# A change to a kernel

A Trainium2 kernel in raw Bass. Each change is traced through the code before it is run; then its result is given, and at the end why.

## The inputs

From the reference program:

~~~python
kernel_name = 'mk_early_fusion_embed_d4_tok_img256_r4_bb0d10'
~~~

The reference program's inputs, by name, type and shape:

~~~text
x: float32 [128, 1, 224, 224]
x_txt: int32 [128, 128]
L0_tok_W: float32 [7, 64]
L0_tok_b: float32 [64]
L0_txt_emb: float32 [12500, 64]
L0_attn_Wq: float32 [64, 64]
L0_attn_Wk: float32 [64, 64]
L0_attn_Wv: float32 [64, 64]
L0_ffn_gate_w: float32 [64, 16]
L0_ffn_gate_b: float32 [16]
L0_ffn_w1: float32 [16, 64, 128]
L0_ffn_b1: float32 [16, 128]
L0_ffn_w2: float32 [16, 128, 64]
L0_ffn_b2: float32 [16, 64]
L0_ffn_gamma: float32 [64]
L0_ffn_beta: float32 [64]
L1_attn_Wqkv: float32 [64, 192]
L1_attn_Wout: float32 [64, 64]
L1_attn_bout: float32 [64]
L1_attn_gamma: float32 [64]
L1_attn_beta: float32 [64]
L1_ffn_route_id: int32 [64]
L1_ffn_Wi: float32 [128, 64]
L1_ffn_bi: float32 [128]
L1_ffn_Wr: float32 [2, 16, 128, 128]
L1_ffn_br: float32 [2, 16, 128]
L1_ffn_Ws: float32 [2, 1, 128, 128]
L1_ffn_bs: float32 [2, 1, 128]
L1_ffn_Wo: float32 [64, 128]
L1_ffn_bo: float32 [64]
L2_attn_Wq: float32 [64, 64]
L2_attn_Wk: float32 [64, 64]
L2_attn_Wv: float32 [64, 64]
L2_ffn_router_w1: float32 [64, 32]
L2_ffn_router_b1: float32 [32]
L2_ffn_router_w2: float32 [32, 6]
L2_ffn_router_b2: float32 [6]
L2_ffn_expert_w1: float32 [6, 64, 64]
L2_ffn_expert_b1: float32 [6, 64]
L2_ffn_expert_w2: float32 [6, 64, 64]
L2_ffn_expert_b2: float32 [6, 64]
L2_ffn_expert_w3: float32 [6, 64, 64]
L2_ffn_expert_b3: float32 [6, 64]
L3_attn_Wq: float32 [64, 64]
L3_attn_bq: float32 [64]
L3_attn_Wk: float32 [64, 64]
L3_attn_bk: float32 [64]
L3_attn_Wv: float32 [64, 64]
L3_attn_bv: float32 [64]
L3_attn_Wo: float32 [64, 64]
L3_attn_bo: float32 [64]
L3_ffn_router_w: float32 [32, 64]
L3_ffn_router_b: float32 [32]
L3_ffn_W1: float32 [32, 64, 16]
L3_ffn_b1: float32 [32, 16]
L3_ffn_W2: float32 [32, 16, 64]
L3_ffn_b2: float32 [32, 64]
~~~

## The kernel

This version passes the check below. Parts that the changes do not touch are left out, as marked.

~~~python
from contextlib import ExitStack
import numpy as np
import concourse.bass as bass
from concourse import mybir
F32 = mybir.dt.float32
BF16 = mybir.dt.bfloat16
I32 = mybir.dt.int32
ALU = mybir.AluOpType
ACT = mybir.ActivationFunctionType
X = mybir.AxisListType.X
P = 128
BATCH, T, D = 128, 192, 64
IMG, TI, TT = 224, 64, 128
HALF = IMG // 2
VOCAB, TAPS = 12500, 5
QN = 2 * T
E0, F0 = 16, 128
E1, F1 = 16, 128
E2, R2 = 6, 32
E3, F3 = 32, 16
HEADS3 = 4
BIG = 1e30
# ... lines 23 to 29 stand in the diff
          ("a1_wq", P), ("a1_wk", P), ("a1_wv", P), ("a1_wo", 8 * P), ("a1_heads", P), ("a1_head", 8),
# ... lines 31 to 37 stand in the diff
          ("a3_wo", P), ("a3_bo", 1), ("a3_heads", 2 * HEADS3),
          ("f3_rw", 2 * D), ("f3_rb", 6 * E3), ("f3_rank", 6 * E3),
          ("f3_w1", 4 * P), ("f3_b1", 4), ("f3_shut", 4 * P), ("f3_w2", 4 * D), ("f3_b2", P)]
def columns(pack):
    at, where = 0, {}
    for name, n in pack:
        where[name] = (at, n)
        at += n
    return where, at
class Chip:
    def __init__(self, nc, quads, hidden, psum, eps):
        self.nc, self.quads, self.hidden, self.psum, self.eps = nc, quads, hidden, psum, eps
        self.operand = {}
        self.semaphores = []
    def semaphore(self, name):
# ... lines 53 to 61 left out
    def bank(self, u, i):
        return self.psum[:, 4 * u + i, :]
    def h_quad(self, q):
        return self.hidden[:, bass.ds(q * QN, QN)]
    def loop(self, eng, body):
        body(0)
        if self.quads > 2:
            with eng.Fori(1, self.quads // 2) as it:
                body(it)
def embedding(chip, images, neighbours):
    nc, op = chip.nc, chip.operand
    group, side = 16, 8
    with ExitStack() as ctx:
        def sb(n, shape, dt=F32):
            return ctx.enter_context(nc.sbuf_tensor(f"emb_{n}", shape, dt))
        def sem(n):
            return chip.semaphore(f"emb_{n}")
# ... lines 79 to 83 left out
        indexed, pool_passed = sem("indexed"), sem("pool_passed")
# ... lines 85 to 92 left out
        def loop(eng, body):
            body(0)
            if chip.quads > 8:
                with eng.Fori(1, chip.quads // 8) as it:
                    body(it)
        def pairs_of(k):
            return chip.hidden[:, bass.ds(k * 8 * T, 8 * T)].rearrange("p (g t) -> p g t", t=T)
        def load(eng, it, half):
            for u in range(2):
                k = 2 * it + u
                if not first(it):
                    eng.wait_ge(rows_done, k - 1)
                some = images[bass.ds(k * group + 8 * half, 8), :, :, :]
                eng.dma_start(image[:, 2 * u + half, :, :],
                              some.rearrange("i o (p a) c -> p (i o) (a c)", a=2)).then_inc(loaded[2 * u + half], 16)
# ... lines 108 to 111 left out
        def _(pool):
            def body(it):
                for u in range(2):
# ... lines 115 to 117 left out
                    pool.sem_inc(pool_passed, 1)
# ... lines 119 to 177 left out
        def _(act):
            def body(it):
                lanes = [(u, 2 * it + u) for u in range(2)]
                load(act, it, 1)
                for u, k in lanes:
                    act.wait_ge(rows_done, k + 1)
                    nc.scalar.activation(by_row[:, u, :, :], chip.psum[0:HALF, 4 * u:4 * u + 2, :],
                                         ACT.Copy).then_inc(by_row_ready, 1)
                for u, k in lanes:
                    act.wait_ge(cols_done, k + 1)
                    nc.scalar.activation(maps[:, u, :, :, :].rearrange("p i r c -> p (i r c)"), chip.bank(u, 2)[0:32, :],
                                         ACT.Copy).then_inc(maps_ready, 1)
                for u, k in lanes:
                    act.wait_ge(weighed, 2 * k + 1)
                    nc.scalar.activation(pairs_of(k)[:, 0:4, TI:T],
                                         chip.bank(u, 3).rearrange("p (g t) -> p g t", t=TT),
                                         ACT.Copy).then_inc(text_act, 1)
            loop(act, body)
        @block.vector
        def _(dve):
            def body(it):
                lanes = [(u, 2 * it + u) for u in range(2)]
                for u, k in lanes:
                    dve.wait_ge(embedded, k + 1)
                    nc.vector.tensor_scalar(pairs_of(k)[:, :, 0:TI].rearrange("p g (r c) -> p g c r", c=side),
                                            chip.bank(u, 0).rearrange("p (c g r) -> p g c r", c=side, g=8),
                                            op["tok_b"], None, ALU.add).then_inc(image_placed, 1)
# ... lines 205 to 209 left out
class Norm:
    def __init__(self, chip, ctx, tag, bank=None):
        nc = chip.nc
        self.chip, self.bank = chip, bank or chip.bank
        self.square = ctx.enter_context(nc.sbuf_tensor(f"{tag}_square", [P, 2, QN], F32))
        self.log = ctx.enter_context(nc.sbuf_tensor(f"{tag}_log", [P, 2, QN], F32))
        self.rstd = ctx.enter_context(nc.sbuf_tensor(f"{tag}_rstd", [P, 2, QN], F32))
        self.centred = chip.semaphore(f"{tag}_centred")
        self.squared = chip.semaphore(f"{tag}_squared")
        self.averaged = chip.semaphore(f"{tag}_averaged")
        self.logged = chip.semaphore(f"{tag}_logged")
        self.rstd_ready = chip.semaphore(f"{tag}_rstd_ready")
        self.ready = chip.semaphore(f"{tag}_ready")
    def centre(self, u, source):
        c = self.chip
        c.nc.tensor.matmul(self.bank(u, 0)[:, 0:QN], c.operand["centre"], source,
                           start=True, stop=True).then_inc(self.centred, 1)
    def squares(self, act, u, q):
        act.wait_ge(self.centred, q + 1)
        self.chip.nc.scalar.activation(self.square[:, u, :], self.bank(u, 0)[:, 0:QN],
                                       ACT.Square).then_inc(self.squared, 1)
    def average(self, pe, u, q):
        c = self.chip
        pe.wait_ge(self.squared, q + 1)
        c.nc.tensor.matmul(self.bank(u, 1)[:, 0:QN], c.operand["mean"], self.square[:, u, :],
                           start=True, stop=True).then_inc(self.averaged, 1)
    def logs(self, act, u, q):
        act.wait_ge(self.averaged, q + 1)
        self.chip.nc.scalar.activation(self.log[:, u, :], self.bank(u, 1)[:, 0:QN], ACT.Ln,
                                       bias=self.chip.eps[:, 0:1]).then_inc(self.logged, 1)
    def powers(self, act, u, q):
        act.wait_ge(self.logged, q + 1)
        self.chip.nc.scalar.activation(self.rstd[:, u, :], self.log[:, u, :], ACT.Exp,
                                       scale=-0.5).then_inc(self.rstd_ready, 1)
    def scale(self, dve, u, q, out):
        dve.wait_ge(self.rstd_ready, q + 1)
        self.chip.nc.vector.tensor_tensor(out, self.bank(u, 0)[:, 0:QN], self.rstd[:, u, :],
                                          ALU.mult).then_inc(self.ready, 1)
def attention(chip, name, score_scale, value_scale):
    nc, op, ident = chip.nc, chip.operand, chip.operand["ident"]
    with ExitStack() as ctx:
        def sb(n, shape, dt=F32):
# ... lines 252 to 447 stand in the diff
        return a.unsqueeze(2).to_broadcast([P, groups, experts])
    source = scores
    for n, (best, hot) in enumerate(((w["best1"], w["hot1"]), (w["best2"], w["hot2"]))):
        step(nc.vector.tensor_reduce(best[:, :], source, X, ALU.max))
        wait()
        step(nc.vector.tensor_tensor(w["equal"][:, :, :], source, wide(best[:, :]), ALU.is_equal))
        wait()
        step(nc.vector.tensor_tensor(w["ranked"][:, :, :], w["equal"][:, :, :], rank, ALU.mult))
        wait()
        step(nc.vector.tensor_reduce(w["first"][:, :], w["ranked"][:, :, :], X, ALU.max))
        wait()
# ... lines 459 to 464 left out
def gates_of_two(chip, dve, step, wait, experts, w, gap_ready, ratio_ready, gates_ready, it, groups=12):
# ... lines 466 to 480 left out
    nc.vector.tensor_tensor(w["gate"][:, :, :], w["gate1"][:, :, :], w["ranked"][:, :, :],
                            ALU.add).then_inc(gates_ready, 1)
    dve.wait_ge(gates_ready, it + 1)
def experts0(chip):
    nc, op = chip.nc, chip.operand
    with ExitStack() as ctx:
        def sb(n, shape, dt=F32):
            return ctx.enter_context(nc.sbuf_tensor(f"f0_{n}", shape, dt))
        def sem(n):
            return chip.semaphore(f"f0_{n}")
        rows = 3 * 2 * E0
        norm = Norm(chip, ctx, "f0_norm", lambda u, i: chip.psum[:, 6 + i, :])
        post = Norm(chip, ctx, "f0_post", lambda u, i: chip.psum[:, 6 + i, :])
        xn = sb("xn", [P, 2, QN])
# ... lines 495 to 501 left out
        parts = sb("parts", [P, 3, 3, 2 * E0], BF16)
# ... lines 503 to 509 left out
        set_up, scored = sem("set_up"), sem("scored")
# ... lines 511 to 522 left out
        yg_ready, h_ready = sem("yg_ready"), sem("h_ready")
        def at_start(q):
            return isinstance(q, int) and q == 0
        def loop(eng, quad):
            def both(it, last):
                for u in range(2):
                    quad(u, 2 * it + u, not (last and u == 1))
# ... lines 530 to 538 left out
        def _(pe):
            def score(u, q):
                pe.wait_ge(norm.ready, q + 1)
                for j in range(3):
                    last = nc.tensor.matmul(chip.psum[:, 7, 2 * E0 * j:2 * E0 * (j + 1)],
                                            xn[:, u, j * P:(j + 1) * P], op["f0_gate_w"], start=True, stop=True)
                last.then_inc(scored, 1)
# ... lines 546 to 552 left out
            def hidden(u, q, e):
# ... lines 554 to 557 left out
                for b in range(2):
                    half = slice(64 * b, 64 * b + 64)
# ... lines 560 to 585 left out
            def quad(u, q, more):
# ... lines 587 to 619 left out
        def _(act):
# ... lines 621 to 628 left out
            def quad(u, q, more):
# ... lines 630 to 670 left out
            nc.vector.tensor_copy(ident_b[:, :], op["ident"]).then_inc(set_up, 1)
# ... lines 672 to 701 left out
            def finish(u, q):
                yield post.scale(dve, u, q, yn[:, u, :])
                dve.wait_ge(post.ready, q + 1)
                yield nc.vector.tensor_scalar(yg[:, u, :], yn[:, u, :], op["f0_gamma"], op["f0_beta"],
                                              ALU.mult, ALU.add).then_inc(yg_ready, 1)
                dve.wait_ge(yg_ready, q + 1)
                yield nc.vector.tensor_tensor(chip.h_quad(q), chip.h_quad(q), yg[:, u, :], ALU.add)
# ... lines 709 to 739 left out
            def quad(u, q, more):
                pool.wait_ge(base_ready, q + 1)
                for e in range(E0):
                    if e:
                        pool.wait_ge(added, E0 * q + e)
                    pool.wait_ge(share_ready[e], q + 1)
                    nc.gpsimd.tensor_tensor(y[:, u, :], y[:, u, :], share[:, e % 2, :], ALU.add).then_inc(added, 1)
            loop(pool, quad)
def linear_attention(chip):
    nc, op, ident = chip.nc, chip.operand, chip.operand["ident"]
    with ExitStack() as ctx:
        def sb(n, shape, dt=F32):
            return ctx.enter_context(nc.sbuf_tensor(f"a1_{n}", shape, dt))
        def sem(n):
            return chip.semaphore(f"a1_{n}")
        norm = Norm(chip, ctx, "a1_norm")
        post = Norm(chip, ctx, "a1_post")
        xn = sb("xn", [P, 2, QN])
        value = sb("value", [P, 2, QN])
        query = sb("query", [P, 2, 3, P])
        peak = sb("peak", [P, 2, 2])
        total = sb("total", [P, 2, 2])
        inverse = sb("inverse", [P, 2, 2])
# ... lines 763 to 771 left out
        cleared = sem("cleared")
        projected, value_ready, query_ready = sem("projected"), sem("value_ready"), sem("query_ready")
        peak_ready, key_ready, inverse_ready = sem("peak_ready"), sem("key_ready"), sem("inverse_ready")
# ... lines 775 to 777 left out
        mixed, y_ready, yg_ready = sem("mixed"), sem("y_ready"), sem("yg_ready")
# ... lines 779 to 920 left out
def routed(chip):
    nc, op = chip.nc, chip.operand
    with ExitStack() as ctx:
        def sb(n, shape, dt=F32):
            return ctx.enter_context(nc.sbuf_tensor(f"f1_{n}", shape, dt))
        def sem(n):
            return chip.semaphore(f"f1_{n}")
        norm = Norm(chip, ctx, "f1_norm")
        xn = sb("xn", [P, 2, QN])
        shared = sb("shared", [P, 2, F1])
        weight = sb("weight", [P, 2, 2, 2, F1])
        bias = sb("bias", [P, 2, 2, 2])
# ... lines 933 to 939 left out
        left, h_ready = sem("left"), sem("h_ready")
# ... lines 941 to 1049 left out
        def sb(n, shape, dt=F32):
            return ctx.enter_context(nc.sbuf_tensor(f"f2_{n}", shape, dt))
        def sem(n):
            return chip.semaphore(f"f2_{n}")
# ... lines 1054 to 1057 left out
        norm = Norm(chip, ctx, "f2_norm", lambda u, i: chip.psum[:, 6 + i, :])
        xn = sb("xn", [P, 2, 2, QN])
# ... lines 1060 to 1063 left out
        top, total, inverse = (sb(n, [P, 12]) for n in ("top", "total", "inverse"))
# ... lines 1065 to 1067 left out
        parts = sb("parts", [P, 6, 3, 2 * E2], BF16)
# ... lines 1069 to 1077 left out
        set_up, routed_done, router_ready, scored = sem("set_up"), sem("routed_done"), sem("router_ready"), sem("scored")
# ... lines 1079 to 1084 left out
        summed, h_ready = sem("summed"), sem("h_ready")
# ... lines 1086 to 1089 left out
            def turn(it, last):
                for parity in range(2):
                    body(2 * it + parity, parity, not (last and parity == 1))
# ... lines 1093 to 1112 left out
            def score(v, q):
                pe.wait_ge(router_ready, q + 1)
                for j in range(3):
                    at = 2 * E2 * (3 * v + j)
                    last = nc.tensor.matmul(chip.psum[:, 6, at:at + 2 * E2], router[:, v, j * P:(j + 1) * P],
                                            op["f2_rw2"][0:2 * R2, :], start=True, stop=True)
                last.then_inc(scored, 1)
# ... lines 1120 to 1271 left out
            nc.vector.tensor_copy(ident_b[:, :], op["ident"]).then_inc(set_up, 1)
# ... lines 1273 to 1369 left out
def heads_attention(chip):
    nc, op, ident = chip.nc, chip.operand, chip.operand["ident"]
    hd = D // HEADS3
    wide = HEADS3 * (P + hd) + 64
    with ExitStack() as ctx:
        def sb(n, shape, dt=F32):
            return ctx.enter_context(nc.sbuf_tensor(f"a3_{n}", shape, dt))
        def sem(n):
            return chip.semaphore(f"a3_{n}")
        square, centred, log, rstd = sb("square", [P, QN]), sb("centred", [P, QN]), sb("log", [P, QN]), sb("rstd", [P, QN])
        xn = sb("xn", [P, 2, QN])
# ... lines 1381 to 1383 left out
        value = sb("value", [P, 2, 2, wide])
        value_z = sb("value_z", [P, 2, 2, wide])
        peak = sb("peak", [P, 2, 3, 2])
        total = sb("total", [P, 2, 3, 2])
        inverse = sb("inverse", [P, 2, 3, 2])
        prob = sb("prob", [P, 2, 3, 2, T])
        even = sb("even", [P, 2, 3, 2, T])
        prob_t = sb("prob_t", [P, 2, 3, QN])
        mix_b = sb("mix_b", [P, QN], BF16)
        mix = sb("mix", [P, QN])
        cleared, pool_passed = sem("cleared"), sem("pool_passed")
        centre_done, centre_kept, average_done, log_ready, rstd_ready, xn_ready = (sem(n) for n in (
            "centre_done", "centre_kept", "average_done", "log_ready", "rstd_ready", "xn_ready"))
        query_done, query_ready, query_b_ready = sem("query_done"), sem("query_ready"), sem("query_b_ready")
        key_done, key_ready, value_done, value_ready = sem("key_done"), sem("key_ready"), sem("value_done"), sem("value_ready")
        heads = range(HEADS3)
        scored, peak_ready, exp_ready, inverse_ready, even_act, even_dve, prob_done, prob_act, prob_dve, mixed = (
            [sem(f"{n}{h}") for h in heads] for n in (
                "scored", "peak_ready", "exp_ready", "inverse_ready", "even_act", "even_dve", "prob_done",
                "prob_act", "prob_dve", "mixed"))
        mix_b_ready, mix_ready, left, h_ready = sem("mix_b_ready"), sem("mix_ready"), sem("left"), sem("h_ready")
        spare = chip.psum[:, 7, 0:QN]
        def scores_of(h):
            at = 3 * (h % 2)
            return chip.psum[:, at:at + 3, 0:QN].rearrange("p c (g t) -> p c g t", t=T)
# ... lines 1409 to 1418 left out
            def both(it, last):
                for u in range(2):
                    quad(u, 2 * it + u, not (last and u == 1), not last)
# ... lines 1422 to 1431 left out
            def centre(q):
                nc.tensor.matmul(spare, op["centre"], chip.h_quad(q), start=True, stop=True).then_inc(centre_done, 1)
            def average(q):
                pe.wait_ge(centre_kept, 2 * q + 2)
                nc.tensor.matmul(spare, op["mean"], square[:, :], start=True, stop=True).then_inc(average_done, 1)
# ... lines 1437 to 1442 left out
            def values(u, q):
                pe.wait_ge(key_ready, q + 1)
                for s in range(3):
                    last = nc.tensor.matmul(spare[:, s * P:(s + 1) * P], xn[:, u, s * P:(s + 1) * P],
                                            op["a3_wv"], start=True, stop=True)
                last.then_inc(value_done, 1)
# ... lines 1449 to 1545 left out
            def deviation(q):
                act.wait_ge(average_done, q + 1)
                nc.scalar.activation(log[:, :], spare, ACT.Ln, bias=chip.eps[:, 0:1]).then_inc(log_ready, 1)
                act.wait_ge(log_ready, q + 1)
                nc.scalar.activation(rstd[:, :], log[:, :], ACT.Exp, scale=-0.5).then_inc(rstd_ready, 1)
# ... lines 1551 to 1598 left out
            def normed(u, q):
                dve.wait_ge(rstd_ready, q + 1)
                nc.vector.tensor_tensor(xn[:, u, :], centred[:, :], rstd[:, :], ALU.mult).then_inc(xn_ready, 1)
# ... lines 1602 to 1624 left out
            def keep_turned(step):
                if step is None:
                    return
                u, q, h = step
                dve.wait_ge(prob_done[h], q + 1)
                before = earlier(u, q, h, 2)
                if before:
                    dve.wait_ge(mixed[before[2]], before[1] + 1)
                nc.vector.tensor_copy(prob_t[:, h % 2, 1, :], turned_of(h, 1)).then_inc(prob_dve[h], 1)
# ... lines 1634 to 1636 left out
            def finish(q):
                dve.wait_ge(left, q + 1)
                nc.vector.scalar_tensor_tensor(chip.h_quad(q), spare, op["a3_bo"],
                                               chip.h_quad(q), ALU.add, ALU.add).then_inc(h_ready, 1)
# ... lines 1641 to 1689 left out
            def quad(u, q, more, more2):
                if more:
                    spread_queries(1 - u, q + 1)
            spread_queries(0, 0)
            loop(pool, quad)
def experts3(chip):
    nc, op, ident = chip.nc, chip.operand, chip.operand["ident"]
    groups = E3 * F3 // P
    with ExitStack() as ctx:
        def sb(n, shape, dt=F32):
            return ctx.enter_context(nc.sbuf_tensor(f"f3_{n}", shape, dt))
        def sem(n):
            return chip.semaphore(f"f3_{n}")
        norm = Norm(chip, ctx, "f3_norm")
        xn = sb("xn", [P, 2, QN])
# ... lines 1705 to 1716 left out
        scored, hot_ready, hot_done = sem("scored"), sem("hot_ready"), sem("hot_done")
# ... lines 1718 to 1725 left out
        def _(pe):
            pe.wait_ge(set_up, 3)
            def body(it):
# ... lines 1729 to 1750 left out
                def hidden(g):
                    for u, q in lanes:
# ... lines 1753 to 1755 left out
                        for b in range(2):
                            half = slice(64 * b, 64 * b + 64)
# ... lines 1758 to 1787 left out
        def _(act):
            nc.scalar.preload_act_table_set("natural_log_exp_and_others")
            def body(it):
# ... lines 1791 to 1801 left out
                for g in range(groups):
                    for u, q in lanes:
# ... lines 1804 to 1806 left out
                        nc.scalar.activation(hid[:, u, g % 2, 0, :], chip.bank(u, 0)[:, 0:QN], ACT.Relu,
                                             bias=op["f3_b1"][:, g:g + 1]).then_inc(hid_act[g], 1)
# ... lines 1809 to 1816 left out
        def _(dve):
# ... lines 1818 to 1823 left out
            def body(it):
# ... lines 1825 to 1845 left out
                for g in range(groups):
                    for u, q in lanes:
# ... lines 1848 to 1850 left out
                        nc.vector.tensor_scalar(hid[:, u, g % 2, 1, :], chip.bank(u, 1)[:, 0:QN],
                                                op["f3_b1"][:, g:g + 1], 0.0, ALU.add, ALU.max).then_inc(hid_dve[g], 1)
                for u, q in lanes:
                    dve.wait_ge(used[groups - 1], q + 1)
                    nc.vector.scalar_tensor_tensor(final[:, u, :], chip.bank(u, 3)[:, 0:QN], 0.0, chip.h_quad(q),
                                                   ALU.max, ALU.add).then_inc(final_ready, 1)
# ... lines 1857 to 1871 left out
def build(nc, images, tokens, neighbours, embed, pack_a, pack_b, pack_c, routes, out, quads=BATCH // 4):
    with ExitStack() as ctx:
        def sb(n, shape, dt=F32):
            return ctx.enter_context(nc.sbuf_tensor(f"{n}_sbuf", shape, dt))
        hidden = sb("hidden", [P, 2 * quads * T])
        eps = sb("eps", [P, 1])
        weights_b = sb("weights_b", [P, columns(PACK_B)[1]])
        psum = ctx.enter_context(nc.psum_tensor("psum", [P, 8, 512], F32))
        chip = Chip(nc, quads, hidden, psum, eps)
        chip.place(PACK_B, weights_b)
        chip.routes = sb("routes", [1, E1 * 4], I32)
        chip.out = out
        loaded = ctx.enter_context(nc.semaphore("loaded"))
# ... lines 1885 to 1923 left out
        chip.end_phase()
        experts3(chip)
        chip.end_phase()
def twice(a):
    out = np.zeros((P,) + a.shape[1:], np.float32)
    out[:a.shape[0]] = a
    out[64:64 + a.shape[0]] = a
    return out
def diagonal(a, rows=64, cols=None):
    cols = a.shape[1] if cols is None else cols
    out = np.zeros((P, 2 * cols), np.float32)
# ... lines 1935 to 1946 stand in the diff
    def haar(n, sign):
        m = np.zeros((n // 2, n))
        m[np.arange(n // 2), 2 * np.arange(n // 2)] = 0.7071067811865476
        m[np.arange(n // 2), 2 * np.arange(n // 2) + 1] = sign * 0.7071067811865476
        return m
    def resize(n):
        step = n / 8
        at = (np.arange(8)[:, None] + 0.5) * step - 0.5
        w = np.maximum(0, 1 - np.abs(at - np.arange(n)[None, :]) / step)
        return w / w.sum(axis=1, keepdims=True)
    low = haar(IMG, 1)
# ... lines 1958 to 1968 left out
def pack_operands(**w):
    w = {k: np.asarray(v) for k, v in w.items()}
    f = filters().reshape(32, IMG)
    eye = np.eye(P)
    parts = {
        "rows": f.reshape(32, HALF, 2).transpose(1, 2, 0).reshape(HALF, 64),
        "cols": f.reshape(32, 2, HALF).transpose(2, 1, 0).reshape(HALF, 64),
        "tok_b": twice(w["L0_tok_b"][:, None]),
        "taps": np.concatenate([eye * t for t in (0.1, 0.2, 0.4, 0.2, 0.1)], axis=1),
        "ident": eye,
        "centre": diagonal(np.eye(D) - 1 / D),
        "mean": diagonal(np.full((D, D), 1 / D)),
    }
# ... lines 1982 to 1988 stand in the diff
        "f0_w1": twice(w["L0_ffn_w1"].transpose(1, 0, 2).reshape(D, -1)),
        "f0_b1": w["L0_ffn_b1"].T,
        "f0_w2": w["L0_ffn_w2"].transpose(1, 0, 2).reshape(F0, -1),
        "f0_b2": np.tile(diagonal(w["L0_ffn_b2"], rows=E0)[0:2 * E0], (3, 1)),
        "f0_pick": np.tile(np.eye(2 * E0).reshape(2 * E0, 2, E0).transpose(0, 2, 1).reshape(2 * E0, -1), (3, 1)),
        "f0_gamma": twice(w["L0_ffn_gamma"][:, None]), "f0_beta": twice(w["L0_ffn_beta"][:, None]),
        "a1_wq": diagonal(w["L1_attn_Wqkv"][:, 0:64]), "a1_wk": diagonal(w["L1_attn_Wqkv"][:, 64:128]),
        "a1_wv": diagonal(w["L1_attn_Wqkv"][:, 128:192]),
        "a1_wo": np.stack([diagonal(np.tile(w["L1_attn_Wout"][8 * jr:8 * jr + 8], (8, 1))) for jr in range(8)], axis=1),
        "a1_heads": np.kron(np.eye(16), np.ones((8, 8))),
        "a1_head": np.kron(np.ones((2, 1)), np.kron(np.eye(8), np.ones((8, 1)))),
# ... lines 2000 to 2013 left out
        "f2_b3": np.tile(diagonal(w["L2_ffn_expert_b3"], rows=E2)[0:2 * E2], (3, 1)),
        "f2_pick": np.tile(np.eye(2 * E2).reshape(2 * E2, 2, 3, 2).transpose(0, 2, 1, 3).reshape(2 * E2, -1), (3, 1)),
# ... lines 2016 to 2030 left out
    for e in range(E2):
        half = slice(64 * (e % 2), 64 * (e % 2) + 64)
# ... lines 2033 to 2060 left out
~~~

## The check

Each version is built for the chip and then run in the instruction-level simulator with its race detector on. The run must end, and the outputs must be finite and agree with the reference within bounds. A version can fail by a data race, a semaphore race, a deadlock, NaN or inf, wrong values, a read of memory that it has not written, or a refusal by the build. The simulator fills memory that was never written with NaN and refuses most reads of bytes that still belong to an earlier tile.

## Change 1, to the kernel above

~~~diff
--- before.py
+++ after.py
@@ -23,7 +23,7 @@
 EPS = 1e-5
 PACK_A = [("rows", 64), ("cols", 64), ("tok_b", 1), ("taps", TAPS * P)]
 PACK_B = [("ident", P), ("centre", P), ("mean", P),
-          ("a0_wk", P), ("a0_wq", P), ("a0_wv", 4 * P),
+          ("a0_wk", P), ("a0_wq", P), ("a0_wv", P),
           ("f0_gate_w", 2 * E0), ("f0_gate_b", 6 * E0), ("f0_rank", 6 * E0),
           ("f0_w1", E0 * F0), ("f0_b1", E0), ("f0_w2", E0 * D), ("f0_b2", P), ("f0_pick", 2 * E0),
           ("f0_gamma", 1), ("f0_beta", 1),
@@ -31,7 +31,7 @@
           ("a1_bo", 1), ("a1_gamma", 1), ("a1_beta", 1)]
 PACK_C = [("f1_wi", F1), ("f1_bi", 1), ("f1_wr", 2 * E1 * F1), ("f1_br", 2 * E1),
           ("f1_ws", 2 * F1), ("f1_bs", 2), ("f1_wo", D), ("f1_bo", 1),
-          ("a2_wk", P), ("a2_wq", P), ("a2_wv", 4 * P),
+          ("a2_wk", P), ("a2_wq", P), ("a2_wv", P),
           ("f2_rw1", 2 * R2), ("f2_rb1", 1), ("f2_rw2", 2 * E2), ("f2_rb2", 12 * E2), ("f2_rank", 6 * E2),
           ("f2_w1", 3 * P), ("f2_b1", 3), ("f2_w2", 3 * P), ("f2_b2", 3), ("f2_w3", 3 * D), ("f2_b3", P), ("f2_pick", 2 * E2),
           ("a3_wq", P), ("a3_bq", 1), ("a3_wk", P), ("a3_bk", 1), ("a3_wv", P), ("a3_bv", P),
@@ -252,196 +252,244 @@
             return ctx.enter_context(nc.sbuf_tensor(f"{name}_{n}", shape, dt))
         def sem(n):
             return chip.semaphore(f"{name}_{n}")
-        norm = Norm(chip, ctx, f"{name}_norm")
         m_t = sb("m_t", [P, P])
+        square, centred, log, rstd = sb("square", [P, QN]), sb("centred", [P, QN]), sb("log", [P, QN]), sb("rstd", [P, QN])
         xn = sb("xn", [P, 2, QN])
         xb = sb("xb", [P, 2, 6, 2, 64])
         ym = sb("ym", [P, 2, QN])
-        xt = sb("xt", [P, 2, 2, P])
-        xz = sb("xz", [P, 2, 2, P])
-        peak = sb("peak", [P, 2, 6])
-        total = sb("total", [P, 2, 6])
-        inverse = sb("inverse", [P, 2, 6])
+        value = sb("value", [P, 2, 2, P])
+        value_z = sb("value_z", [P, 2, 2, P])
+        peak = sb("peak", [P, 2, 3, 2])
+        total = sb("total", [P, 2, 3, 2])
+        inverse = sb("inverse", [P, 2, 3, 2])
         prob = sb("prob", [P, 2, 3, 2, T])
+        even = sb("even", [P, 2, 3, 2, T])
         prob_t = sb("prob_t", [P, 2, 3, QN])
-        mix = sb("mix", [P, 2, 3, 2, 64])
-        mix_t = sb("mix_t", [P, 2, 2, 3, 64])
-        m_done, m_ready = sem("m_done"), sem("m_ready")
-        cleared, pool_passed = sem("cleared"), sem("pool_passed")
-        xb_ready, ym_done, ym_ready = sem("xb_ready"), sem("ym_done"), sem("ym_ready")
-        xt_done, xt_ready, xz_ready = sem("xt_done"), sem("xt_ready"), sem("xz_ready")
-        scored, peak_ready, exp_ready = sem("scored"), sem("peak_ready"), sem("exp_ready")
-        inverse_ready = sem("inverse_ready")
-        prob_done, prob_act, prob_dve = sem("prob_done"), sem("prob_act"), sem("prob_dve")
-        mixed, mix_ready, mix_done, mix_t_ready = sem("mixed"), sem("mix_ready"), sem("mix_done"), sem("mix_t_ready")
-        valued, h_ready = sem("valued"), sem("h_ready")
-        def scores_of(u, pair):
-            two = chip.psum[:, 4 * u + 2 * pair:4 * u + 2 * pair + 2, :]
-            return two.rearrange("p b (c n) -> p (b c) n", n=256)[:, 0:3, 0:T]
+        m_done, m_ready, cleared, pool_passed = sem("m_done"), sem("m_ready"), sem("cleared"), sem("pool_passed")
+        centre_done, square_ready, centred_ready, average_done, log_ready, rstd_ready, xn_ready = (sem(n) for n in (
+            "centre_done", "square_ready", "centred_ready", "average_done", "log_ready", "rstd_ready", "xn_ready"))
+        xb_ready, ym_done, ym_ready, value_done, value_ready = (sem(n) for n in (
+            "xb_ready", "ym_done", "ym_ready", "value_done", "value_ready"))
+        scored, peak_ready, exp_ready, inverse_ready, even_act, even_dve = (sem(n) for n in (
+            "scored", "peak_ready", "exp_ready", "inverse_ready", "even_act", "even_dve"))
+        prob_done, prob_act, prob_dve, mixed, h_ready = (sem(n) for n in (
+            "prob_done", "prob_act", "prob_dve", "mixed", "h_ready"))
+        spare = chip.psum[:, 7, 0:QN]
+        def scores_of(u):
+            return chip.psum[:, 3 * u:3 * u + 3, 0:QN].rearrange("p c (g t) -> p c g t", t=T)
+        def below(q, n):
+            return isinstance(q, int) and q < n
+        def loop(eng, quad):
+            turns = chip.quads // 2
+            def both(it, last):
+                for u in range(2):
+                    quad(u, 2 * it + u, not (last and u == 1), not last)
+            both(0, turns == 1)
+            if turns > 2:
+                with eng.Fori(1, turns - 1) as it:
+                    both(it, False)
+            if turns > 1:
+                both(turns - 1, True)
         block = ctx.enter_context(nc.Block())
         @block.tensor
         def _(pe):
-            nc.tensor.matmul(chip.bank(0, 3)[:, 0:P], op[f"{name}_wk"], op[f"{name}_wq"],
-                             start=True, stop=True).then_inc(m_done, 1)
+            def centre(q):
+                if not below(q, 1):
+                    pe.wait_ge(ym_ready, q)
+                nc.tensor.matmul(spare, op["centre"], chip.h_quad(q), start=True, stop=True).then_inc(centre_done, 1)
+            def average(q):
+                pe.wait_ge(square_ready, q + 1)
+                pe.wait_ge(centred_ready, q + 1)
+                nc.tensor.matmul(spare, op["mean"], square[:, :], start=True, stop=True).then_inc(average_done, 1)
+            def multiply_m(u, q):
+                pe.wait_ge(xn_ready, q + 1)
+                nc.tensor.matmul(spare, m_t[:, :], xn[:, u, :], start=True, stop=True).then_inc(ym_done, 1)
+            def score(u, q):
+                pe.wait_ge(xb_ready, q + 1)
+                pe.wait_ge(ym_ready, q + 1)
+                if not below(q, 2):
+                    pe.wait_ge(prob_act, 2 * q - 2)
+                    pe.wait_ge(prob_dve, q - 1)
+                for c in range(3):
+                    for pair in range(2):
+                        last = nc.tensor.matmul(scores_of(u)[:, c, pair, :],
+                                                xb[:, u, 3 * pair + c, :, :].rearrange("p b t -> p (b t)"),
+                                                ym[:, u, pair * T:(pair + 1) * T], start=True, stop=True)
+                last.then_inc(scored, 1)
+            def turn(u, q):
+                pe.wait_ge(even_dve, q + 1)
+                pe.wait_ge(even_act, q + 1)
+                for s in range(3):
+                    for c in range(3):
+                        probs = even[:, u, c, :, :].rearrange("p g t -> p (g t)")[:, s * P:(s + 1) * P]
+                        last = nc.tensor.transpose(chip.psum[:, 3 * u + s, c * P:(c + 1) * P], probs, ident)
+                last.then_inc(prob_done, 1)
+            def mixing(u, q):
+                pe.wait_ge(prob_act, 2 * q + 2)
+                pe.wait_ge(prob_dve, q + 1)
+                if below(q, chip.quads - 1) or not isinstance(q, int):
+                    pe.wait_ge(value_ready, q + 2)
+                for pair in range(2):
+                    for middle in (False, True):
+                        for b in range(2):
+                            v = (value_z if middle else value)[:, u, pair, b * D:(b + 1) * D]
+                            probs = prob_t[:, u, 1 if middle else 2 * pair, :].rearrange(
+                                "p (c b t) -> p b c t", c=3, b=2)[:, b, :, :]
+                            last = nc.tensor.matmul(
+                                chip.psum[64 * b:64 * b + 64, 6, pair * T:(pair + 1) * T]
+                                .rearrange("p (c t) -> p c t", c=3), v, probs,
+                                start=(pair == 0 and not middle), stop=middle, skip_group_check=True)
+                last.then_inc(mixed, 1)
+            def values(u, q):
+                if not below(q, 2):
+                    pe.wait_ge(h_ready, q - 1)
+                elif q == 1:
+                    pe.wait_ge(value_ready, 1)
+                for s in range(3):
+                    last = nc.tensor.matmul(chip.psum[:, 6, s * P:(s + 1) * P], xn[:, u, s * P:(s + 1) * P],
+                                            op[f"{name}_wv"], start=True, stop=True)
+                last.then_inc(value_done, 1)
+            def quad(u, q, more, more2):
+                score(u, q)
+                if more:
+                    multiply_m(1 - u, q + 1)
+                if not below(q, 2):
+                    mixing(u, q - 2)
+                if more2:
+                    centre(q + 2)
+                if not below(q, 1):
+                    turn(1 - u, q - 1)
+                values(u, q)
+                if more2:
+                    average(q + 2)
+            nc.tensor.matmul(spare[:, 0:P], op[f"{name}_wk"], op[f"{name}_wq"], start=True, stop=True).then_inc(m_done, 1)
             pe.wait_ge(m_ready, 1)
-            pe.wait_ge(cleared, 2)
-            def body(it):
-                lanes = [(u, 2 * it + u) for u in range(2)]
-                for u, q in lanes:
-                    if not (isinstance(it, int) and it == 0):
-                        pe.wait_ge(h_ready, q - 1)
-                    norm.centre(u, chip.h_quad(q))
-                for u, q in lanes:
-                    norm.average(pe, u, q)
-                for u, q in lanes:
-                    pe.wait_ge(norm.ready, q + 1)
-                    nc.tensor.matmul(chip.bank(u, 1)[:, 0:QN], m_t[:, :], xn[:, u, :],
-                                     start=True, stop=True).then_inc(ym_done, 1)
-                    for s, out in ((0, chip.bank(u, 2)[:, 0:P]), (2, chip.bank(u, 2)[:, P:2 * P]),
-                                   (1, chip.bank(u, 3)[:, 0:P])):
-                        last = nc.tensor.transpose(out, xn[:, u, s * P:(s + 1) * P], ident)
-                    last.then_inc(xt_done, 1)
-                for u, q in lanes:
-                    pe.wait_ge(xb_ready, q + 1)
-                    pe.wait_ge(ym_ready, q + 1)
-                    pe.wait_ge(xt_ready, q + 1)
-                    pe.wait_ge(xz_ready, q + 1)
-                    for pair in range(2):
-                        for c in range(3):
-                            last = nc.tensor.matmul(scores_of(u, pair)[:, c, :],
-                                                    xb[:, u, 3 * pair + c, :, :].rearrange("p b t -> p (b t)"),
-                                                    ym[:, u, pair * T:(pair + 1) * T], start=True, stop=True)
-                        last.then_inc(scored, 1)
-                for u, q in lanes:
-                    pe.wait_ge(exp_ready, 2 * q + 2)
-                    for s in range(3):
-                        for c in range(3):
-                            keys = prob[:, u, c, :, :].rearrange("p g t -> p (g t)")[:, s * P:(s + 1) * P]
-                            last = nc.tensor.transpose(chip.bank(u, s)[:, c * P:(c + 1) * P], keys, ident)
-                        last.then_inc(prob_done, 1)
-                for u, q in lanes:
-                    pe.wait_ge(prob_act, 2 * q + 2)
-                    pe.wait_ge(prob_dve, q + 1)
-                    for pair in range(2):
-                        for c in range(3):
-                            out = chip.bank(u, 3 if pair else 0)[:, c * P:(c + 1) * P]
-                            nc.tensor.matmul(out, prob_t[:, u, 2 * pair, c * P:(c + 1) * P], xt[:, u, pair, :],
-                                             start=True, stop=False)
-                            last = nc.tensor.matmul(out, prob_t[:, u, 1, c * P:(c + 1) * P], xz[:, u, pair, :],
-                                                    start=False, stop=True)
-                    last.then_inc(mixed, 1)
-                for u, q in lanes:
-                    pe.wait_ge(mix_ready, q + 1)
-                    for c in range(3):
-                        last = nc.tensor.transpose(chip.bank(u, 1)[:, c * P:(c + 1) * P],
-                                                   mix[:, u, c, :, :].rearrange("p g d -> p (g d)"), ident)
-                    last.then_inc(mix_done, 1)
-                for u, q in lanes:
-                    pe.wait_ge(mix_t_ready, q + 1)
-                    for pair in range(2):
-                        for b in range(2):
-                            wv = op[f"{name}_wv"][:, (2 * pair + b) * P:(2 * pair + b + 1) * P]
-                            last = nc.tensor.matmul(chip.bank(u, 2)[:, pair * T:(pair + 1) * T], wv,
-                                                    mix_t[:, u, b, :, :].rearrange("p c t -> p (c t)"),
-                                                    start=(b == 0), stop=(b == 1))
-                    last.then_inc(valued, 1)
-            chip.loop(pe, body)
+            centre(0)
+            average(0)
+            multiply_m(0, 0)
+            centre(1)
+            average(1)
+            loop(pe, quad)
+            turn(1, chip.quads - 1)
+            pe.wait_ge(value_ready, chip.quads)
+            mixing(0, chip.quads - 2)
+            pe.wait_ge(h_ready, chip.quads - 1)
+            mixing(1, chip.quads - 1)
         @block.scalar
         def _(act):
             nc.scalar.preload_act_table_set("natural_log_exp_and_others")
+            def squares(q):
+                act.wait_ge(centre_done, q + 1)
+                nc.scalar.activation(square[:, :], spare, ACT.Square).then_inc(square_ready, 1)
+            def deviation(q):
+                act.wait_ge(average_done, q + 1)
+                nc.scalar.activation(log[:, :], spare, ACT.Ln, bias=chip.eps[:, 0:1]).then_inc(log_ready, 1)
+                act.wait_ge(log_ready, q + 1)
+                nc.scalar.activation(rstd[:, :], log[:, :], ACT.Exp, scale=-0.5).then_inc(rstd_ready, 1)
+            def keep_ym(u, q):
+                act.wait_ge(ym_done, q + 1)
+                nc.scalar.activation(ym[:, u, :], spare, ACT.Copy).then_inc(ym_ready, 1)
+            def keep_turned(u, q):
+                act.wait_ge(prob_done, q + 1)
+                for s in (0, 2):
+                    nc.scalar.activation(prob_t[:, u, s, :], chip.psum[:, 3 * u + s, 0:QN], ACT.Copy).then_inc(prob_act, 1)
+            def quad(u, q, more, more2):
+                if more:
+                    deviation(q + 1)
+                    keep_ym(1 - u, q + 1)
+                act.wait_ge(peak_ready, q + 1)
+                for c in range(3):
+                    for pair in range(2):
+                        last = nc.scalar.activation(prob[:, u, c, pair, :], scores_of(u)[:, c, pair, :], ACT.Exp,
+                                                    bias=peak[:, u, c, pair:pair + 1],
+                                                    accum_out=total[:, u, c, pair:pair + 1])
+                last.then_inc(exp_ready, 1)
+                if more2:
+                    squares(q + 2)
+                if not below(q, 1):
+                    keep_turned(1 - u, q - 1)
+                act.wait_ge(inverse_ready, q + 1)
+                for pair in range(2):
+                    last = nc.scalar.activation(even[:, u, 2, pair, :], prob[:, u, 2, pair, :], ACT.Copy,
+                                                scale=inverse[:, u, 2, pair:pair + 1])
+                last.then_inc(even_act, 1)
             act.wait_ge(m_done, 1)
-            nc.scalar.activation(m_t[:, :], chip.bank(0, 3)[:, 0:P], ACT.Copy,
-                                 scale=score_scale).then_inc(m_ready, 1)
-            def body(it):
-                lanes = [(u, 2 * it + u) for u in range(2)]
-                for u, q in lanes:
-                    norm.squares(act, u, q)
-                for u, q in lanes:
-                    norm.logs(act, u, q)
-                for u, q in lanes:
-                    norm.powers(act, u, q)
-                for u, q in lanes:
-                    act.wait_ge(ym_done, q + 1)
-                    nc.scalar.activation(ym[:, u, :], chip.bank(u, 1)[:, 0:QN], ACT.Copy).then_inc(ym_ready, 1)
-                    act.wait_ge(xt_done, q + 1)
-                    nc.scalar.activation(xt[:, u, :, :], chip.bank(u, 2)[:, 0:2 * P].rearrange("p (g d) -> p g d", g=2),
-                                         ACT.Copy).then_inc(xt_ready, 1)
-                for u, q in lanes:
-                    for pair in range(2):
-                        act.wait_ge(peak_ready, 2 * q + pair + 1)
-                        for c in range(3):
-                            last = nc.scalar.activation(prob[:, u, c, pair, :], scores_of(u, pair)[:, c, :], ACT.Exp,
-                                                        bias=peak[:, u, 3 * pair + c:3 * pair + c + 1],
-                                                        accum_out=total[:, u, 3 * pair + c:3 * pair + c + 1])
-                        last.then_inc(exp_ready, 1)
-                for u, q in lanes:
-                    for s in (0, 2):
-                        act.wait_ge(prob_done, 3 * q + s + 1)
-                        nc.scalar.activation(prob_t[:, u, s, :], chip.bank(u, s)[:, 0:QN],
-                                             ACT.Copy).then_inc(prob_act, 1)
-                for u, q in lanes:
-                    act.wait_ge(mix_done, q + 1)
-                    nc.scalar.activation(mix_t[:, u, :, :, :].rearrange("p b c t -> p c b t"),
-                                         chip.bank(u, 1)[:, 0:QN].rearrange("p (c b t) -> p c b t", c=3, b=2),
-                                         ACT.Copy).then_inc(mix_t_ready, 1)
-            chip.loop(act, body)
+            nc.scalar.activation(m_t[:, :], spare[:, 0:P], ACT.Copy, scale=score_scale).then_inc(m_ready, 1)
+            squares(0)
+            deviation(0)
+            keep_ym(0, 0)
+            squares(1)
+            loop(act, quad)
+            keep_turned(1, chip.quads - 1)
         @block.vector
         def _(dve):
-            def body(it):
-                lanes = [(u, 2 * it + u) for u in range(2)]
-                for u, q in lanes:
-                    norm.scale(dve, u, q, xn[:, u, :])
-                for u, q in lanes:
-                    dve.wait_ge(xt_done, q + 1)
+            def keep_centred(q):
+                dve.wait_ge(centre_done, q + 1)
+                nc.vector.tensor_copy(centred[:, :], spare).then_inc(centred_ready, 1)
+            def normed(u, q):
+                dve.wait_ge(rstd_ready, q + 1)
+                dve.wait_ge(centred_ready, q + 1)
+                nc.vector.tensor_tensor(xn[:, u, :], centred[:, :], rstd[:, :], ALU.mult).then_inc(xn_ready, 1)
+            def keep_turned(u, q):
+                dve.wait_ge(prob_done, q + 1)
+                nc.vector.tensor_copy(prob_t[:, u, 1, :], chip.psum[:, 3 * u + 1, 0:QN]).then_inc(prob_dve, 1)
+            def finish(q):
+                dve.wait_ge(mixed, q + 1)
+                nc.vector.scalar_tensor_tensor(chip.h_quad(q), chip.psum[:, 6, 0:QN], value_scale,
+                                               chip.h_quad(q), ALU.mult, ALU.add).then_inc(h_ready, 1)
+            def keep_values(u, q):
+                dve.wait_ge(value_done, q + 1)
+                slices = chip.psum[:, 6, 0:QN].rearrange("p (s d) -> p s d", d=P)
+                nc.vector.tensor_copy(value[:, u, :, :], slices[:, 0:3:2, :])
+                for pair in range(2):
+                    half = slice(64 * pair, 64 * pair + 64)
+                    last = nc.vector.tensor_copy(value_z[half, u, pair, :], slices[half, 1, :])
+                last.then_inc(value_ready, 1)
+            def quad(u, q, more, more2):
+                if more:
+                    normed(1 - u, q + 1)
+                dve.wait_ge(scored, q + 1)
+                nc.vector.tensor_reduce(peak[:, u, :, :], scores_of(u), X, ALU.max, negate=True).then_inc(peak_ready, 1)
+                if not below(q, 2):
+                    finish(q - 2)
+                if more2:
+                    keep_centred(q + 2)
+                if not below(q, 1):
+                    keep_turned(1 - u, q - 1)
+                dve.wait_ge(exp_ready, q + 1)
+                nc.vector.reciprocal(inverse[:, u, :, :], total[:, u, :, :]).then_inc(inverse_ready, 1)
+                keep_values(u, q)
+                dve.wait_ge(inverse_ready, q + 1)
+                for c in range(2):
                     for pair in range(2):
-                        half = slice(64 * pair, 64 * pair + 64)
-                        last = nc.vector.tensor_copy(xz[half, u, pair, :], chip.bank(u, 3)[half, 0:P])
-                    last.then_inc(xz_ready, 1)
-                for u, q in lanes:
-                    for pair in range(2):
-                        dve.wait_ge(scored, 2 * q + pair + 1)
-                        nc.vector.tensor_reduce(peak[:, u, 3 * pair:3 * pair + 3], scores_of(u, pair), X, ALU.max,
-                                                negate=True).then_inc(peak_ready, 1)
-                for u, q in lanes:
-                    dve.wait_ge(exp_ready, 2 * q + 2)
-                    nc.vector.reciprocal(inverse[:, u, :], total[:, u, :]).then_inc(inverse_ready, 1)
-                for u, q in lanes:
-                    dve.wait_ge(prob_done, 3 * q + 2)
-                    nc.vector.tensor_copy(prob_t[:, u, 1, :], chip.bank(u, 1)[:, 0:QN]).then_inc(prob_dve, 1)
-                for u, q in lanes:
-                    dve.wait_ge(mixed, q + 1)
-                    dve.wait_ge(inverse_ready, q + 1)
-                    for b in range(2):
-                        half = slice(64 * b, 64 * b + 64)
-                        for pair in range(2):
-                            out = chip.bank(u, 3 if pair else 0)[half, 0:QN].rearrange("p (c b d) -> p c b d", c=3, b=2)
-                            last = nc.vector.tensor_tensor(
-                                mix[half, u, :, pair, :], out[:, :, b, :],
-                                inverse[half, u, 3 * pair:3 * pair + 3].unsqueeze(2).to_broadcast([64, 3, 64]), ALU.mult)
-                    last.then_inc(mix_ready, 1)
-                for u, q in lanes:
-                    dve.wait_ge(valued, q + 1)
-                    nc.vector.scalar_tensor_tensor(chip.h_quad(q), chip.bank(u, 2)[:, 0:QN], value_scale,
-                                                   chip.h_quad(q), ALU.mult, ALU.add).then_inc(h_ready, 1)
-            chip.loop(dve, body)
+                        last = nc.vector.tensor_scalar(even[:, u, c, pair, :], prob[:, u, c, pair, :],
+                                                       inverse[:, u, c, pair:pair + 1], None, ALU.mult)
+                last.then_inc(even_dve, 1)
+            keep_centred(0)
+            normed(0, 0)
+            keep_centred(1)
+            dve.wait_ge(cleared, 2)
+            loop(dve, quad)
+            keep_turned(1, chip.quads - 1)
+            finish(chip.quads - 2)
+            finish(chip.quads - 1)
         @block.gpsimd
         def _(pool):
+            nc.gpsimd.memset(value_z[:, :, :, :], 0.0).then_inc(cleared, 1)
             nc.gpsimd.memset(xb[:, :, :, :, :], 0.0).then_inc(cleared, 1)
-            nc.gpsimd.memset(xz[:, :, :, :], 0.0).then_inc(cleared, 1)
-            def body(it):
-                lanes = [(u, 2 * it + u) for u in range(2)]
-                for u, q in lanes:
-                    pool.wait_ge(norm.ready, q + 1)
-                    if not (isinstance(it, int) and it == 0):
-                        pool.wait_ge(scored, 2 * q - 2)
-                    pool.wait_ge(cleared, 2)
-                    pool.sem_inc(pool_passed, 1)
-                    for b in range(2):
-                        half = slice(64 * b, 64 * b + 64)
-                        last = nc.gpsimd.tensor_copy(xb[half, u, :, b, :],
-                                                     xn[half, u, :].rearrange("p (c t) -> p c t", t=64))
-                    last.then_inc(xb_ready, 1)
-            chip.loop(pool, body)
+            pool.wait_ge(cleared, 2)
+            def spread_queries(u, q):
+                pool.wait_ge(xn_ready, q + 1)
+                if not below(q, 2):
+                    pool.wait_ge(scored, q - 1)
+                pool.sem_inc(pool_passed, 1)
+                for b in range(2):
+                    half = slice(64 * b, 64 * b + 64)
+                    last = nc.gpsimd.tensor_copy(xb[half, u, :, b, :],
+                                                 xn[half, u, :].rearrange("p (c t) -> p c t", t=64))
+                last.then_inc(xb_ready, 1)
+            spread_queries(0, 0)
+            loop(pool, lambda u, q, more, more2: spread_queries(1 - u, q + 1) if more else None)
 def top_two(chip, dve, step, wait, scores, rank, experts, w, groups=12):
     nc = chip.nc
     def wide(a):
@@ -1935,12 +1983,6 @@
     for b in range(2):
         out[b * rows:b * rows + a.shape[0], b * cols:b * cols + a.shape[1]] = a
     return out
-def placed(a):
-    out = np.zeros((P, 4, P), np.float32)
-    for g in range(2):
-        for b in range(2):
-            out[64 * g:64 * g + 64, 2 * g + b, 64 * b:64 * b + 64] = a
-    return out.reshape(P, 4 * P)
 def spread(a, n=6):
     return np.tile(np.asarray(a).reshape(1, -1), (P, n))
 def filters():
@@ -1982,7 +2024,7 @@
     for n, layer in (("a0", "L0"), ("a2", "L2")):
         parts[f"{n}_wk"] = diagonal(w[f"{layer}_attn_Wk"])
         parts[f"{n}_wq"] = diagonal(w[f"{layer}_attn_Wq"])
-        parts[f"{n}_wv"] = placed(w[f"{layer}_attn_Wv"].T)
+        parts[f"{n}_wv"] = diagonal(w[f"{layer}_attn_Wv"].T)
     parts |= {
         "f0_gate_w": diagonal(w["L0_ffn_gate_w"]), "f0_gate_b": spread(w["L0_ffn_gate_b"]),
         "f0_rank": spread(np.arange(E0, 0, -1)),
~~~

### Trace

1. Hunks in order.
- `PACK_B`: `a0_wv` shrinks from `4 * P` to `P` columns.
- `PACK_C`: `a2_wv` likewise.
- `attention` buffers: `Norm` goes; new `square`, `centred`, `log`, `rstd` (single slot), `value`, `value_z`, `even`. `spare` is bank 7, scores of lane u take banks 3u..3u+2, bank 6 holds values and the mix.
- PE, ACT, DVE and Pool become a pipelined `quad` loop with prologue and tail, with the semaphores `centre_done` to `h_ready`. `quads = 128 // 4 = 32`.
- `placed` is removed; `wv` is packed with `diagonal`.

2. Packs. `diagonal(Wv.T)` gives [128, 128], matching `P`. `values` uses `op[f"{name}_wv"]` whole as the moving operand, writing 128 columns. `placed` had its printed caller in the changed line.

3. Bank 7, writers. PE order: m matmul, `centre(0)`, `average(0)`, `multiply_m(0, 0)`, `centre(1)`, `average(1)`, then in quad q `multiply_m(q+1)`, `centre(q+2)`, `average(q+2)`. Can a write overtake a reader?
- `centre(0)` follows `pe.wait_ge(m_ready, 1)`.
- `average(q)` waits `square_ready` and `centred_ready` ≥ q+1, both readers of the centred data.
- `multiply_m` waits `xn_ready ≥ q+1`, which follows `rstd_ready`, `log_ready` and so the `Ln` read of `spare`.
- `centre(q)` waits `ym_ready ≥ q`: for q=2 that is `keep_ym(1, 1)`; for q=31 it is 31, from `keep_ym` of quad index 30.
Every write is held behind its readers.

4. Bank 7, readers. After `centre(0)` raises `centre_done` to 1:
- ACT `squares(0)`: `act.wait_ge(centre_done, q + 1)`, then `activation(square[:, :], spare, ACT.Square)`.
- DVE `keep_centred(0)`: `dve.wait_ge(centre_done, q + 1)`, then `tensor_copy(centred[:, :], spare)`.
Both read `psum[:, 7, 0:384]` on all 128 partitions. Does anything order one after the other? `keep_centred(0)` is the first DVE instruction of the block and waits on nothing from ACT. `squares(0)` follows only the `m_t` copy and waits on nothing from DVE. `square_ready` is awaited by PE alone, in `average`; `centred_ready` by PE and by DVE's `normed`. The Trainium skill, "PSUM — Partial Sum Buffer", states that two different engines on one bank and quadrant at once collide, a ScalarE read with a VectorE read included, and that colliding readers get wrong data. One increment releases both reads, so they are unordered in every build and meet on all four quadrants of bank 7. The pair recurs: `squares(1)` and `keep_centred(1)` at `centre_done = 2`, then `squares(q + 2)` and `keep_centred(q + 2)` up to index 31. The removed `Norm.scale` read its bank only after `rstd_ready`, downstream of `squared`; that ordering left with it. This is a bank conflict in the prologue of the first `attention` call.

5. Single-slot `square`, `centred`, `log`, `rstd`. `keep_centred(1)` rewrites `centred` after `centre_done = 2`, which follows `ym_ready ≥ 1`, `ym_done`, `xn_ready ≥ 1`, so `normed(0, 0)` has completed. `squares(1)` rewrites `square` after `average(0)` by the same chain. `deviation(1)` waits `average_done ≥ 2`, later still. No slot is reused early.

6. Score banks 3u..3u+2. `score(u, q)` writes columns `pair*192` to `pair*192+192`, inside 512. DVE reduces after `scored ≥ q+1` (now one increment per quad); ACT's `Exp` reads after `peak_ready ≥ q+1`, so these two readers are serial. `turn` waits `even_dve` and `even_act`, both behind `inverse_ready` and `exp_ready`. After `prob_done ≥ q+1` ACT reads banks 3u and 3u+2, DVE bank 3u+1: different banks. `score(q)` waits `prob_act ≥ 2q-2` and `prob_dve ≥ q-1`: q=2 gives 2 and 1, exactly `keep_turned` of index 0; q=31 gives 60 and 30, index 29. The counts agree.

7. Bank 6. Order on PE: `values(0)`, `values(1)`, `mixing(0)`, `values(2)`, `mixing(1)`, `values(3)`.
- `values(1)` waits `value_ready ≥ 1`.
- `mixing(0)` waits `value_ready ≥ 2`, so `keep_values(1)` has drained the bank.
- `values(2)` waits `h_ready ≥ 1`, from `finish(0)`.
- Tail: `value_ready ≥ 32`, `mixing(0, 30)`, `h_ready ≥ 31`, `mixing(1, 31)`; in the last, `below(31, 31)` is false, so the unreachable wait for 33 is skipped.
Only DVE reads bank 6. `keep_values(u, q)` overwrites `value[:, u]` after `value_done ≥ q+1`; `mixing(q-2)` was issued earlier, and the Trainium skill, "TensorE: Matmul & The Clock Gate", states that matmuls complete in program order. That closes the reuse.

8. Accumulation flags in `mixing`. Pair 0, `middle=False`: b=0 starts on partitions 0–63, b=1 on 64–127, each clearing the bits of its own quadrants over the whole bank. Pair 0 middle adds on columns 0–191. Pair 1, `middle=False`, `start=False`, finds columns 192–383 clear and overwrites; its middle adds. Each pair's first write finds its bits cleared and overwrites, so stale `values` data is not summed.

9. Mix arithmetic. The keys of the two pairs form 384 columns in three chunks: chunk 0 is pair 0 keys 0–127, chunk 1 is pair 0 keys 128–191 on rows 0–63 and pair 1 keys 0–63 on rows 64–127, chunk 2 is pair 1 keys 64–191. `value` takes `slices[:, 0:3:2, :]`; `value_z[half, u, pair, :]` keeps only the matching half, the rest zero from the `memset`. `dve.wait_ge(cleared, 2)` stands before the loop, so the zeros precede those copies. `even` is written for c=0,1 by DVE and c=2 by ACT, covering all that `turn` reads. Output lands feature-major on partitions 64b, the layout of `h_quad`.

10. Pool. `spread_queries` waits `xn_ready ≥ q+1` and, from q=2, `scored ≥ q-1`, the score of q-2 that last read `xb[:, u]`. `normed(q)` rewrites `xn[:, u]` behind `average(q)`, which PE issues after `score(q-2)` (itself waiting `xb_ready`) and `values(q-2)`. Operands are SBUF only, legal for GpSimd.

11. Progress. PE quad 2: `mixing(0)` needs `keep_turned` of index 0, in ACT and DVE quad 1, after `turn(0)` in PE quad 1, which needs `even_*` from quad 0. `values(2)` needs `finish(0)` in DVE quad 2, which needs `scored ≥ 3` and `mixed ≥ 1`, both issued earlier. DVE `normed(q+1)` needs `average(q+1)` from PE quad q-1. No cycle appears, and `more2` is false for 30 and 31 and `more` is false for 31, so no index passes 31.

12. Space. `even` adds 2·3·2·192·4 = 9216 bytes; the `Norm` trio (9216) becomes four single tiles (6144); `mix` and `mix_t` (6144) go; each pack shrinks by 1536. The total does not grow.

13. Weighing. Counts, reuse waits, flags and layout close in steps 3 and 5 to 12. The one open fault is step 4: ACT's `Square` and DVE's `tensor_copy` read bank 7 with no order between them, first at `centre_done = 1`, before any output exists. The forecast is a PSUM bank conflict reported as a data race in the prologue of the first attention phase.

Verdict before the run: it fails with a data race (chance of passing: 14 in 100).

### Result

The version failed with a data race.

~~~text
PsumBankConflict: PSUM bank conflict (core 0): Activation READ(psum) and the earlier DVE READ(psum) both use PSUM bank 7, partitions 0-31, and nothing orders them: the earlier instruction is DVE instruction #18 and engine Activation is only synchronized with DVE instructions through #17.
Prior Instruction I-1887 : DVE TensorCopy wait:S[a0_centre_done]>=1 out=[dt.float32@a0_centred_set:[[384, 128], [1, 384]]] in=[dt.float32@psum_set+3584:[[4096, 128], [1, 384]]]  update:S[a0_centred_ready]++1
Current Instruction I-1742 : ACT Activation wait:S[a0_centre_done]>=1 out=[dt.float32@a0_square_set:[[384, 128], [1, 384]]] in=[dt.float32@psum_set+3584:[[4096, 128], [1, 384]], 0, 1, 0] func=ActivationFunctionType.Square  update:S[a0_square_ready]++1
~~~

## Trying a fix

Step 4 found this fault: the current line, I-1742, is ACT's `squares(0)`, the prior line, I-1887, DVE's `keep_centred(0)`. Both wait only for `a0_centre_done` ≥ 1 and read bank 7. A wait for `centred_ready` in `squares` orders every such pair.

~~~diff
--- before.py
+++ after.py
@@ -381,4 +381,5 @@
             def squares(q):
                 act.wait_ge(centre_done, q + 1)
+                act.wait_ge(centred_ready, q + 1)
                 nc.scalar.activation(square[:, :], spare, ACT.Square).then_inc(square_ready, 1)
             def deviation(q):
~~~

`centred_ready` reaches q+1 when the DVE copy of index q completes, so `Square` follows it. The new risk is a cycle: before `keep_centred(q + 2)` DVE needs `deviation(q + 1)`, scores and `mixing(q - 2)`, whose ACT work all precedes `squares(q + 2)`. No count or space changes. Banks 0 to 6 show two readers only in series or on different banks. A later fault hidden by this early stop remains the main doubt. Chance of passing: 87 in 100.

The patched version passed the check.

The run confirms the added wait: no bank conflict or deadlock appears, and no second fault lay behind the first. It does not show chip behaviour, as the patched version was not run on a chip. The patch cures the fault and gives up the overlap of `Square` with the DVE copy and, in the loop, with `finish(q - 2)`, which DVE issues before that copy. The older `centre_done` wait in `squares` and the `centred_ready` wait in `average` are now implied by others.

## Why change 1 failed

The rule comes from the Trainium skill, "PSUM — Partial Sum Buffer": two engines may not touch one bank × quadrant at once, two reads included. Before the change `Norm.scale` was protected by its wait on `rstd_ready`, which lies behind `squared` through `averaged` and `logged`.

On a chip. Harm would come wherever the two reads overlap in time (not run): that page says such a pairing raises `PSUM_COLLISION` and colliding readers mostly get wrong data.

The trace in hindsight. Step 4 decided it and holds: it named the pair and the bank, and traced why the removed `Norm.scale` had been safe. Step 12 leaves out the swap of `xt` and `xz` for `value` and `value_z`, which is equal in size; its total holds on recount: +9216 − 3072 − 6144 = 0 before the packs shrink. The patched version keeps the code of steps 6 to 10, and its pass supports those closures in the simulator only. Step 11 had to be traced again with the new wait of ACT on DVE, and no cycle appeared.

To carry over. When a rewrite gives one PSUM result two readers on ScalarE and VectorE, check that one is ordered after the other, directly or through a chain of waits as in `Norm.scale`, or reads an SBUF copy; a shared wait on the producing matmul does not order the two reads, and two reads of one bank × quadrant collide where they overlap in time.
